# A change to a kernel

A Trainium2 kernel in raw Bass. Each change is traced through the code before it is run; then its result is given, and at the end why.

## The inputs

From the reference program:

~~~python
kernel_name = 'mk_conv_preact_d4_conv_nchw384_r2_9b6290'
~~~

The reference program's inputs, by name, type and shape:

~~~text
x: float32 [16, 192, 32, 32]
L0_conv_w_large: float32 [192, 1, 13, 13]
L0_conv_w_small: float32 [192, 1, 3, 3]
L0_conv_g_l: float32 [192]
L0_conv_b_l: float32 [192]
L0_conv_m_l: float32 [192]
L0_conv_v_l: float32 [192]
L0_conv_g_s: float32 [192]
L0_conv_b_s: float32 [192]
L0_conv_m_s: float32 [192]
L0_conv_v_s: float32 [192]
L0_conv_g_i: float32 [192]
L0_conv_b_i: float32 [192]
L0_conv_m_i: float32 [192]
L0_conv_v_i: float32 [192]
L1_conv_w_qkv: float32 [576, 192]
L1_conv_b_qkv: float32 [576]
L1_conv_w_proj: float32 [192, 192]
L1_conv_b_proj: float32 [192]
L1_conv_bias_table: float32 [49, 6]
L2_conv_W_proj: float32 [416, 192]
L2_conv_b_proj: float32 [416]
L2_conv_A_log: float32 [192, 16]
L2_conv_D: float32 [192]
L2_conv_dt_bias: float32 [192]
L2_conv_W_out: float32 [192, 192]
L2_conv_b_out: float32 [192]
L3_conv_W_proj: float32 [416, 192]
L3_conv_b_proj: float32 [416]
L3_conv_A_log: float32 [192, 16]
L3_conv_D: float32 [192]
L3_conv_dt_bias: float32 [192]
L3_conv_W_out: float32 [192, 192]
L3_conv_b_out: float32 [192]
~~~

## The kernel

This version passes the check below. Parts that the changes do not touch are left out, as marked.

~~~python
import numpy as np
from contextlib import ExitStack
import concourse.bass as bass
from concourse import mybir
F32 = mybir.dt.float32
BF16 = mybir.dt.bfloat16
ALU = mybir.AluOpType
ACT = mybir.ActivationFunctionType
AX = mybir.AxisListType
TAPS, STRIP, STRIPS, IMAGES = 13, 4, 8, 16
ROWS_PER_WINDOW, WINDOWS = 4, 4
J = 16
STEP, QUAD, QUADS = 12, 4, 3
GROUP_CH = 6
# ... lines 15 to 20 stand in the diff
        self.first = isinstance(it, int) and it == 0 and s == 0
    def count(self, per_step, more):
        return self.it * (2 * per_step) + (self.s * per_step + more)
    def channel(self, more):
        return self.it * (2 * STEP) + (self.s * STEP + more)
def conv_layer(nc, tag, x_src, x_dst, w, consts):
    ctx = ExitStack()
    with ctx:
        sb = lambda name, shape, dt=F32: ctx.enter_context(nc.sbuf_tensor(f"{tag}_{name}", shape, dt))
        ps = lambda name, shape: ctx.enter_context(nc.psum_tensor(f"{tag}_{name}", shape, F32))
        sem = lambda name: ctx.enter_context(nc.semaphore(f"{tag}_{name}"))
        PIX = STRIP * 32
        TAP_ROWS = ROWS_PER_WINDOW * TAPS
        COLS = (STRIPS + 3) * IMAGES
        KERNEL = 192 * J
        x = sb("x", [128, 192, PIX])
        toeplitz = [sb(f"toeplitz{i}", [128, STEP, 32, J]) for i in range(2)]
        xn = sb("xn", [128, 2, STEP, PIX])
        strips_t = [sb(f"strips_t{i}", [128, QUAD, COLS]) for i in range(2)]
        w_hi_mid = sb("w_hi_mid", [KT, 192, J], BF16)
        w_low = sb("w_low", [KT, 192, J], BF16)
        select = sb("select", [KT, 32, 128], BF16)
        shift_all = sb("shift_all", [128, 192])
        ident = sb("ident", [128, 128])
        strip_avg = sb("strip_avg", [128, 128])
        stats = sb("stats", [128, 4, 2, 6])
        moments = sb("moments", [128, 4, 2])
        g_mom = sb("g_mom", [128, 4, 2])
        var_eps = sb("var_eps", [128, 4])
        rstd = sb("rstd", [128, 4])
        shift = sb("shift", [128, 4])
# ... lines 52 to 69 stand in the diff
        norm_step, averaged, rstd_made, xn_made = sem("norm_step"), sem("averaged"), sem("rstd_made"), sem("xn_made")
        shifted = sem("shifted")
        stats_seen = sem("stats_seen")
        transposed, strips_made = sem("transposed"), sem("strips_made")
        t_filled, t_drained = sem("t_filled"), sem("t_drained")
        conv_done, added = sem("conv_done"), sem("added")
        PAIRS_OF_STEPS = STEPS // 2
        src = x_src.rearrange("b c h w -> b c (h w)")
        dst = x_dst.rearrange("b c h w -> b c (h w)")
        N_CONSTS = 13
        def schedule(eng, step):
            for s in range(2):
                step(Step(0, s))
            with eng.Fori(1, PAIRS_OF_STEPS - 1) as it:
                for s in range(2):
# ... lines 85 to 90 stand in the diff
            return not is_step(k, STEPS - 1)
        def has_next_pair(k):
            return not (isinstance(k.it, int) and k.it == PAIRS_OF_STEPS - 1)
        def channels(k, first, n):
            c0 = k.channel(first)
            return slice(c0, c0 + n) if isinstance(c0, int) else bass.ds(c0, n)
# ... lines 97 to 108 stand in the diff
                def load(first_pair):
                    for strip in range(STRIPS):
                        c0 = first_pair * (2 * STEP)
                        sl = slice(c0, c0 + 2 * STEP) if isinstance(c0, int) else bass.ds(c0, 2 * STEP)
                        sp.dma_start(x[IMAGES * strip:IMAGES * (strip + 1), sl, :],
                                     src[:, sl, PIX * strip:PIX * (strip + 1)]).then_inc(x_loaded, 16)
                def store(pair):
                    sp.wait_ge(added, pair * (2 * QUADS) + 2 * QUADS)
                    c0 = pair * (2 * STEP)
                    sl = slice(c0, c0 + 2 * STEP) if isinstance(c0, int) else bass.ds(c0, 2 * STEP)
                    for strip in range(STRIPS):
                        sp.dma_start(dst[:, sl, PIX * strip:PIX * (strip + 1)],
                                     x[IMAGES * strip:IMAGES * (strip + 1), sl, :]).then_inc(stored, 16)
                sp.wait_ge(power_made, 2)
# ... lines 123 to 130 stand in the diff
                    store(pair)
                sp.wait_ge(stored, 16 * STRIPS * PAIRS_OF_STEPS)
            @block.tensor
            def _(pe):
                def average(pair):
                    pe.wait_ge(norm_step, pair * 8 + 4)
                    nc.tensor.matmul(out_ps[:, 1, 0:8], strip_avg[:, :], moments[:].rearrange("p a b -> p (a b)"),
                                     start=True, stop=True).then_inc(averaged, 1)
                def transposes(k, q):
                    half, quad = (k.s, q) if q < QUADS else (1 - k.s, 0)
                    slot = (QUADS * k.s + q) % 2
                    if quad == 0:
                        pe.wait_ge(xn_made, k.count(1, 1 if q == 0 else 2))
                    if not (isinstance(k.it, int) and k.it == 0 and QUADS * k.s + q < 2):
                        pe.wait_ge(strips_made, k.count(QUADS, q - 1))
                    for i in range(QUAD):
                        last = nc.tensor.transpose(tr_ps[:, slot, PIX * i:PIX * (i + 1)],
                                                   xn[:, half, QUAD * quad + i, :], ident[:, :])
                    last.then_inc(transposed, 1)
                def build(k, fills):
                    for i in fills:
                        unit = i % 2
                        if k is None:
                            if i >= 2:
                                pe.wait_ge(t_drained, i - 1)
                            cs = slice(0, STEP)
                        else:
                            pe.wait_ge(t_drained, k.count(T_FILLS, T_FILLS + i - 1))
                            cs = channels(k, STEP, STEP)
                        for xi in range(X_PER_FILL):
                            for part, t in enumerate((w_hi_mid, w_low)):
                                last = nc.tensor.matmul(t_ps[:, unit, xi, 0:192],
                                                        select[:, X_PER_FILL * i + xi, :], t[:, cs, :],
                                                        start=(part == 0), stop=(part == 1))
                        last.then_inc(t_filled, 1)
                def convolve(k, q):
                    slot = (QUADS * k.s + q) % 2
                    if q == 0:
                        pe.wait_ge(t_drained, k.count(T_FILLS, T_FILLS))
                    pe.wait_ge(strips_made, k.count(QUADS, q + 1))
                    if not (isinstance(k.it, int) and k.it == 0 and QUADS * k.s + q < 2):
                        pe.wait_ge(added, k.count(QUADS, q - 1))
                    for i in range(QUAD):
                        for o in range(WINDOWS):
                            first = 4 * (WINDOWS - 1 - o)
                            last = nc.tensor.matmul(out_ps[:, slot, PIX * i:PIX * (i + 1)],
                                                    strips_t[slot][:, i, IMAGES * o:IMAGES * o + 128],
                                                    toeplitz[k.s][:, QUAD * q + i, :, first:first + 4],
                                                    start=(o == 0), stop=(o == WINDOWS - 1))
# ... lines 180 to 185 stand in the diff
                            build(k, range(3 * q, min(3 * q + 3, T_FILLS)))
                        if k.s == 0 and q == 1 and has_next_pair(k):
                            if not k.first:
                                pe.wait_ge(added, k.count(QUADS, 0))
                            average(k.it + 1)
                            pe.wait_ge(norm_step, k.it * 8 + 13)
                        convolve(k, q)
                pe.wait_ge(consts_loaded, 16 * N_CONSTS)
                average(0)
                pe.wait_ge(weights_made, 1)
                build(None, range(T_FILLS))
                transposes(Step(0, 0), 0)
                schedule(pe, step)
            @block.scalar
            def _(act):
                def evacuate(k, i):
                    buf = 0 if k is None else 1 - k.s
                    act.wait_ge(t_filled, i + 1 if k is None else k.count(T_FILLS, T_FILLS + i + 1))
                    if k is not None and i == 0 and not k.first:
                        act.wait_ge(conv_done, k.count(QUADS, 0))
                    nc.scalar.activation(
                        toeplitz[buf][:, :, X_PER_FILL * i:X_PER_FILL * (i + 1), :].rearrange("p c x j -> p x c j"),
                        t_ps[:, i % 2, :, 0:192].rearrange("p x (c j) -> p x c j", j=J),
# ... lines 209 to 216 left out
            @block.vector
            def _(dve):
                def norm_stats(pair, cs):
                    dve.wait_ge(x_loaded, pair * (16 * STRIPS) + 16 * STRIPS)
                    for g in range(4):
                        for half in range(2):
                            last = nc.vector.bn_stats(stats[:, g, half, :],
                                                      x[:, cs(GROUP_CH * g + 3 * half, 3), :].rearrange("p c x -> p (c x)"))
                    last.then_inc(norm_step, 1)
                    dve.wait_ge(norm_step, pair * 8 + 1)
                    dve.sem_inc(stats_seen, 1)
                    for g in range(4):
                        last = nc.vector.bn_aggr(moments[:, g, :], stats[:, g, :, :].rearrange("p a b -> p (a b)"))
                    last.then_inc(norm_step, 1)
                    dve.wait_ge(norm_step, pair * 8 + 2)
                    nc.vector.tensor_tensor(g_mom[:, :, 0], moments[:, :, 0], moments[:, :, 0], ALU.mult).then_inc(norm_step, 1)
                    dve.wait_ge(norm_step, pair * 8 + 3)
                    nc.vector.tensor_tensor(moments[:, :, 1], moments[:, :, 1], g_mom[:, :, 0], ALU.add).then_inc(norm_step, 1)
                def norm_finish(pair):
                    dve.wait_ge(averaged, pair + 1)
                    nc.vector.tensor_copy(g_mom[:].rearrange("p a b -> p (a b)"), out_ps[:, 1, 0:8]).then_inc(norm_step, 1)
                    dve.wait_ge(norm_step, pair * 8 + 5)
                    nc.vector.tensor_tensor(var_eps[:, :], g_mom[:, :, 0], g_mom[:, :, 0], ALU.mult).then_inc(norm_step, 1)
                    dve.wait_ge(norm_step, pair * 8 + 6)
                    nc.vector.scalar_tensor_tensor(var_eps[:, :], g_mom[:, :, 1], 1e-5, var_eps[:, :],
                                                   ALU.add, ALU.subtract).then_inc(norm_step, 1)
                    dve.wait_ge(rstd_made, pair + 1)
                    nc.vector.scalar_tensor_tensor(shift[:, :], g_mom[:, :, 0], -1.0, rstd[:, :],
                                                   ALU.mult, ALU.mult).then_inc(norm_step, 1)
                    dve.wait_ge(norm_step, pair * 8 + 8)
                def normalise(pair, half, cs):
                    for g in range(2):
                        gg = 2 * half + g
                        last = nc.vector.tensor_scalar(
                            xn[:, half, GROUP_CH * g:GROUP_CH * (g + 1), :].rearrange("p c x -> p (c x)"),
                            x[:, cs(GROUP_CH * gg, GROUP_CH), :].rearrange("p c x -> p (c x)"),
                            rstd[:, gg:gg + 1], shift[:, gg:gg + 1], ALU.mult, ALU.add)
                    last.then_inc(xn_made, 1)
                def strips(k, q):
                    slot = (QUADS * k.s + q) % 2
                    dve.wait_ge(transposed, k.count(QUADS, q + 1))
                    if not (isinstance(k.it, int) and k.it == 0 and QUADS * k.s + q < 2):
                        dve.wait_ge(conv_done, k.count(QUADS, q - 1))
                    t = tr_ps[:, slot, :].rearrange("p (c m) -> p c m", c=QUAD)
                    nc.vector.tensor_copy(strips_t[slot][0:64, :, 2 * IMAGES:2 * IMAGES + 128], t[64:128, :, :])
                    nc.vector.tensor_copy(strips_t[slot][64:128, :, IMAGES:IMAGES + 128], t[0:64, :, :]).then_inc(strips_made, 1)
                def add(k, q):
                    slot = (QUADS * k.s + q) % 2
                    dve.wait_ge(conv_done, k.count(QUADS, q + 1))
# ... lines 266 to 268 left out
                    nc.vector.tensor_tensor(view, out_ps[:, slot, :].rearrange("p (c x y) -> p c y x", c=QUAD, y=STRIP),
                                            view, ALU.add).then_inc(added, 1)
                def in_pair(k, pairs_on):
                    c0 = k.it * (2 * STEP) + 2 * STEP * pairs_on
                    return lambda a, n: slice(c0 + a, c0 + a + n) if isinstance(c0, int) else bass.ds(c0 + a, n)
                def step(k):
                    nxt = in_pair(k, 1)
                    for q in range(QUADS):
                        if q + 1 < QUADS or has_next(k):
                            strips(k, q + 1)
                        if not (k.first and q == 0):
                            add(k, q - 1)
                        if not has_next_pair(k):
                            continue
                        if k.s == 0 and q == 0:
                            norm_stats(k.it + 1, nxt)
                        if k.s == 0 and q == 1:
                            norm_finish(k.it + 1)
                        if k.s == 1 and q == 0:
# ... lines 288 to 340 stand in the diff
                strips(Step(0, 0), 0)
                schedule(dve, step)
                add(Step(PAIRS_OF_STEPS - 1, 1), 2)
            @block.gpsimd
            def _(pool):
                def power(pair):
                    pool.wait_ge(norm_step, pair * 8 + 7)
# ... lines 348 to 353 stand in the diff
                                            ALU.add).then_inc(shifted, 1)
                def step(k):
                    add_shift(k)
                    if k.s == 0 and has_next_pair(k):
                        power(k.it + 1)
                pool.wait_ge(power_made, 1)
                nc.gpsimd.tensor_tensor(variances[:, :], variances[:, :], minus_half[0:96, :], ALU.pow).then_inc(power_made, 1)
                power(0)
                schedule(pool, step)
class Batch:
    def __init__(self, it, s):
        self.it, self.s = it, s
        self.first = isinstance(it, int) and it == 0 and s == 0
    def count(self, per_batch, more):
        return self.it * (2 * per_batch) + (self.s * per_batch + more)
CHUNK = 96
S_STEPS, S_RING, U_RING = 12, 4, 3
# ... lines 371 to 386 left out
FIRST_FILLS = ["norm", "de.0", "de.1", "de.2", "bc", "bt", "x.0", "x.1", "dx.0", "x.2", "dx.1", "dx.2"]
MAIN_FILLS = flat(fill_order(False, False))
EARLY = len(MAIN_FILLS) - len(flat(fill_order(True, False)))
class Fill:
    def __init__(self, it, per_pair, offset):
        self.number = it * per_pair + offset
# ... lines 393 to 397 left out
def ssm_layers(nc, x_src, x_dst, w2, w3, consts, images):
# ... lines 399 to 402 left out
    with ctx:
        sb = lambda name, shape, dt=F32: ctx.enter_context(nc.sbuf_tensor(f"{tag}_{name}", shape, dt))
        ps = lambda name, shape: ctx.enter_context(nc.psum_tensor(f"{tag}_{name}", shape, F32))
        sem = lambda name: ctx.enter_context(nc.semaphore(f"{tag}_{name}"))
        C, L, HALF = CHUNK, 1024, 512
# ... lines 408 to 410 left out
        xn = sb("xn", [C + 1, 2, 2, HALF])
# ... lines 412 to 453 left out
        x_loaded = sem("x_loaded")
# ... lines 455 to 497 left out
        def fill(n, name):
# ... lines 499 to 502 left out
            offset = len(FIRST_FILLS) - (0 if host.first else EARLY) + host.s * per
            return Fill(host.it, 2 * per, offset + flat(slots(host)).index(name))
        def ring(kind, i):
            return USES.index((kind, i)) % U_RING
        def await_place(eng, n, kind, i):
            use = USES.index((kind, i)) - U_RING
            if use < 0:
                if not n.first:
                    eng.wait_ge(scanned, n.count(SCANS, 2 * use + 2))
            elif USES[use][0] == "u":
                eng.wait_ge(scanned, n.count(SCANS, 2 * USES[use][1] + 2))
            elif n.first:
                eng.wait_ge(scanned, n.count(SCANS, 2 * USES[use - U_RING][1] + 2))
            else:
                eng.wait_ge(out_taken, before(n).count(3, USES[use][1] + 1))
# ... lines 518 to 520 left out
        def await_fill(eng, f):
            eng.wait_ge(filled, f.number + 1)
        def await_drained(eng, f):
            eng.wait_ge(drained, f.number + 1)
        def schedule(eng, prologue, early, late, tail):
# ... lines 526 to 532 left out
            for layer in range(2):
# ... lines 534 to 538 left out
                if last > first:
                    with eng.Fori(first, last) as it:
# ... lines 541 to 555 left out
        with nc.Block() as block:
            @block.sync
            def _(sp):
                def load(n):
                    sp.dma_start(x[:, :, :], image(sources, n).rearrange("(c p) h w -> p c (h w)", p=C)).then_inc(x_loaded, 16)
# ... lines 561 to 574 left out
                def load_c(n, q):
                    if not n.first:
                        sp.wait_ge(c_applied, n.count(S_STEPS, q - 3))
                    for par in range(2):
                        rows = c_dram[n.s].rearrange("(q i a) t -> q a i t", i=2, a=2)[q, par]
                        sp.dma_start(c_rep[64 * par:64 * par + 64, 2 * q:2 * q + 2, :],
                                     rows[None, :, :].to_broadcast([64, 2, L])).then_inc(c_loaded[q], 16)
                def load_delta(n, db):
                    sp.wait_ge(delta_made, n.count(3, db + 1))
                    if db == 2 and not n.first:
                        sp.sem_inc(delta_seen, 1)
                        sp.wait_ge(decay_made, n.count(TILES_S, 0))
                        sp.sem_inc(rep_free, 1)
# ... lines 588 to 591 left out
                def prologue(n):
                    load(n)
# ... lines 594 to 601 left out
                    sp.dma_start(xn[C:C + 1, :, :, :], consts["ones"]).then_inc(consts_loaded, 16)
                    sp.wait_ge(xn_made, 1)
                    load(after(n))
# ... lines 605 to 618 left out
                def late(n):
# ... lines 620 to 622 left out
                    if not is_last(n) and not is_last(m):
                        sp.wait_ge(xn_made, m.count(1, 1))
                        load(after(m))
# ... lines 626 to 628 left out
                    if not is_last(n):
# ... lines 630 to 632 left out
                        sp.sem_inc(c_store_seen, 1)
                        load_c(m, 0)
                        sp.wait_ge(decay_made, n.count(TILES_S, 16))
                        sp.sem_inc(rep_free, 1)
# ... lines 637 to 642 left out
            @block.tensor
            def _(pe):
                def fill_u(n, w):
# ... lines 646 to 651 left out
                    if not (n.first and w < U_RING):
                        await_place(pe, n, "u", w)
                        pe.sem_inc(window_free, 1)
                    for c in range(8):
                        k, g = divmod(c, 2)
                        for r in (2 * win, 2 * win + 1):
                            rows = slice(32 * r, 32 * r + 32)
                            for par in range(2):
                                at = 256 * g + 64 * k
                                made = nc.tensor.matmul(u_ps[64 * par:64 * par + 64, ring("u", w), r - 2 * win, at:at + 64],
                                                        dx_t[rows, n.s, db, k, 64 * g:64 * g + 64],
                                                        b_diag[rows, npq, c, par, :], start=True, stop=True)
                                if c == 7:
                                    made.then_inc(u_filled, 1)
# ... lines 666 to 682 left out
                def project(n, wt, db):
                    pe.wait_ge(xn_made, n.count(1, 1))
                    for ci in range(2):
                        for g in range(2):
                            last = nc.tensor.matmul(scratch[64 * g:64 * g + 64, :], wt[n.layer][:, ci, 64 * db:64 * db + 64],
                                                    xn[:, ci, g, :], start=(ci == 0), stop=(ci == 1))
                    last.then_inc(filled, 1)
                def project_bc(n):
                    pe.wait_ge(xn_made, n.count(1, 1))
                    for ci in range(2):
                        for i in range(4):
                            which, g = divmod(i, 2)
                            last = nc.tensor.matmul(scratch[32 * i:32 * i + 32, :], w_bc[n.layer][:, ci, 32 * which:32 * which + 32],
                                                    xn[:, ci, g, :], start=(ci == 0), stop=(ci == 1))
                    last.then_inc(filled, 1)
                def turn_b(n):
                    pe.wait_ge(bc_kept, n.count(1, 1))
                    pe.sem_inc(rows_seen, 1)
# ... lines 701 to 709 left out
                def project_out(host, n, q):
# ... lines 711 to 716 left out
                    pe.sem_inc(window_free, 1)
                    for db in range(3):
                        for g in range(2):
                            for e in range(2):
                                rows = slice(64 * g, 64 * g + 64)
# ... lines 722 to 775 left out
            @block.scalar
            def _(act):
                def exps(n, s):
# ... lines 779 to 781 left out
                    for npi in range(2):
# ... lines 783 to 785 left out
                        nc.scalar.activation(decay[:, 2 * (s % 2) + npi, :], delta_rep[:, db, :], ACT.Exp,
                                             scale=a_neg[:, n.layer, col:col + 1]).then_inc(decay_made, 1)
# ... lines 788 to 790 left out
                def take_norm(n):
# ... lines 792 to 794 left out
                    nc.scalar.activation(g_neg_mean[:, :], scratch[0:C, 0:2], ACT.Copy, scale=-1.0).then_inc(norm_step, 1)
# ... lines 796 to 801 left out
                    for ci in range(2):
                        last = nc.scalar.activation(var_eps[:, ci:ci + 1], g_mean_sq[:, ci:ci + 1], ACT.Identity,
                                                    scale=-1.0, bias=g_sq_eps[:, ci:ci + 1])
                    last.then_inc(norm_step, 1)
                def normalise(n):
                    act.wait_ge(shift_made, n.count(1, 1))
                    for ci in range(2):
                        for g in range(2):
                            last = nc.scalar.activation(by_lane(xn[0:C, ci, g, :]), of_half(x[:, ci, :], g), ACT.Identity,
                                                        scale=rstd[:, ci:ci + 1], bias=shift[:, ci:ci + 1])
                    last.then_inc(xn_made, 1)
                def take_delta(n, db):
# ... lines 814 to 821 left out
                    nc.scalar.activation(delta[:, db, :], delta[:, db, :], ACT.Exp, scale=-1.0).then_inc(soft_step, 1)
# ... lines 823 to 834 left out
                def take_x(n, db):
                    f = fill(n, f"x.{db}")
                    await_fill(act, f)
                    nc.scalar.activation(in_order(y_sb[:, n.s, db, :]), by_lane(scratch[:, :]), ACT.Copy,
                                         scale=d_skip[n.layer][:, db:db + 1])
# ... lines 840 to 915 left out
            @block.vector
            def _(dve):
                def scan(n, s, win, npi):
# ... lines 919 to 927 left out
                    t = slice(win * HALF, (win + 1) * HALF)
                    u = u_ps[:, ring("u", 2 * s + win), :, :].rearrange("p r (t n) -> p n (r t)", n=2)[:, npi]
                    start = 0.0 if win == 0 else h[:, s % S_RING, npi, HALF - 1:HALF]
                    nc.vector.tensor_tensor_scan(h[:, s % S_RING, npi, t], decay[:, 2 * (s % 2) + npi, t], u, start,
                                                 ALU.mult, ALU.add).then_inc(scanned, 1)
                def channel_stats(n, ci):
                    if ci == 0:
                        dve.wait_ge(x_loaded, n.count(16, 16))
# ... lines 936 to 938 left out
                def channel_moments(n):
                    dve.wait_ge(stats_made, n.count(4, 4))
                    dve.sem_inc(stats_seen, 1)
# ... lines 942 to 944 left out
                def diagonals(n, npq):
# ... lines 946 to 948 left out
                    b = b[:, :, None, :].to_broadcast([128, 16, 32, 2])
                    m = lane[:, :].rearrange("p (j i) -> p j i", i=2)[:, None, :, :].to_broadcast([128, 16, 32, 2])
                    nc.vector.tensor_tensor(b_diag[:, npq].rearrange("p c a (j i) -> p (c a) j i", i=2), b, m,
                                            ALU.mult).then_inc(diag_made, 1)
                def keep_y(n, db):
                    dve.wait_ge(y_summed, n.count(S_STEPS, 4 * db + 4))
                    nc.vector.tensor_tensor(y_sb[:, n.s, db, :], y_ps[:, :], y_sb[:, n.s, db, :], ALU.add).then_inc(y_kept, 1)
                def prologue(n):
# ... lines 957 to 963 left out
                    nc.vector.tensor_scalar(a_neg[:, :, :], a_neg[:, :, :], -1.0, None, ALU.mult).then_inc(consts_made, 1)
# ... lines 965 to 990 left out
            @block.gpsimd
            def _(pool):
                def apply_c(n, s):
# ... lines 994 to 998 left out
                    nc.gpsimd.tensor_tensor(view, view, c_rep[:, 2 * q:2 * q + 2, :], ALU.mult).then_inc(c_applied, 1)
                def power(n):
# ... lines 1001 to 1003 left out
                    nc.gpsimd.tensor_tensor(shift[:, :], g_neg_mean[:, :], rstd[:, :], ALU.mult).then_inc(shift_made, 1)
                def finish_delta(n, db):
                    pool.wait_ge(soft_step, n.count(6, 2 * db + 2))
                    nc.gpsimd.tensor_tensor(delta[:, db, :], relu[:, :], delta[:, db, :], ALU.add).then_inc(delta_made, 1)
                def make_dx(n, db):
# ... lines 1009 to 1016 left out
                    nc.gpsimd.tensor_tensor(view(dx[:, :]), view(x_kept[:, :]), d, ALU.mult).then_inc(dx_made, 1)
                def add_residual(n, q):
# ... lines 1019 to 1021 left out
                    nc.gpsimd.tensor_tensor(x_res[:, q, :], x_res[:, q, :], o_sb[:, q, :], ALU.add).then_inc(res_added, 1)
# ... lines 1023 to 1059 left out
MASK_ROWS = slice(64, 112)
A_FILLS = 59
DEN_AT = (3, 2, 1)
def quadrant(i):
    return slice(HEAD * i, HEAD * (i + 1))
def halo(tile):
# ... lines 1066 to 1068 left out
    return r0, r1, (r1 - r0) * TILE_W, (r1 - r0) * (TILE_W + PAD), (slice(0, PAD) if tx == 0 else slice(TILE_W - PAD, TILE_W))
def tile_at(tile):
    ty, tx = tile
    first = 512 * tx + 128 * ty
    return slice(first, first + 128)
def attention(nc, tag, x_src, x_dst, w, consts, batches):
    L, HALF = 1024, 512
    ctx = ExitStack()
    with ctx:
        sb = lambda name, shape, dt=F32: ctx.enter_context(nc.sbuf_tensor(f"{tag}_{name}", shape, dt))
        ps = lambda name, shape: ctx.enter_context(nc.psum_tensor(f"{tag}_{name}", shape, F32))
        sem = lambda name: ctx.enter_context(nc.semaphore(f"{tag}_{name}"))
        x = sb("x", [CHUNK, 2, L])
        x_res = sb("x_res", [CHUNK, 2, L])
        xn = sb("xn", [CHUNK, 2, L])
# ... lines 1084 to 1133 left out
        x_loaded, res_loaded, out_stored = sem("x_loaded"), sem("res_loaded"), sem("out_stored")
# ... lines 1135 to 1152 left out
        class Use:
            def __init__(self, n, offset):
                self.unit = (A_FILLS * n.s + offset) % 2
                self.number = n.it * (2 * A_FILLS) + (A_FILLS * n.s + offset)
                self.before = n.it * A_FILLS + (A_FILLS * n.s + offset) // 2
# ... lines 1158 to 1178 left out
        def await_all(eng, waits):
            for semaphore, value in waits:
                eng.wait_ge(semaphore, value)
                eng.sem_inc(wait_passed, 1)
        def await_fill(eng, f):
            eng.wait_ge(filled, f.number + 1)
        def await_drained(eng, f):
            eng.wait_ge(drained[f.unit], f.before + 1)
# ... lines 1187 to 1190 left out
        def schedule(eng, prologue, main, tail):
# ... lines 1192 to 1194 left out
            if last_pair > 1:
                with eng.Fori(1, last_pair) as it:
# ... lines 1197 to 1205 left out
        src = x_src.rearrange("b (c p) h w -> b p c (h w)", p=CHUNK)
# ... lines 1207 to 1211 left out
        with nc.Block() as block:
            @block.sync
            def _(sp):
                sp.dma_start(x[:, :, :], src[0]).then_inc(x_loaded, 16)
# ... lines 1216 to 1223 left out
                def load(n):
                    sp.dma_start(x[:, :, :], src[n.count(1, 0)]).then_inc(x_loaded, 16)
                def load_residual(n):
                    sp.dma_start(x_res[:, :, :], src[n.count(1, 0)]).then_inc(res_loaded, 16)
                def move_parts(n):
                    m = after(n)
                    q, k = 0, 1
                    for part, (t, made, k_made, places) in enumerate((
# ... lines 1232 to 1236 left out
                        sp.wait_ge(made, m.count(k_made, k_made))
# ... lines 1238 to 1241 left out
                        for base, out, side in places:
                            for first_row, h0, h1 in ((0 + 128 * side, 0, 4), (256 + 64 * side, 4, 6)):
                                rows = qk_dram[part, first_row:first_row + (h1 - h0) * HEAD, :].rearrange("(h d) t -> d h t", d=HEAD)
                                sp.dma_start(out[m.s][base:base + 32, h0:h1, :], rows).then_inc(part_loaded[part], 16)
# ... lines 1246 to 1260 left out
                def prologue():
                    load_residual(ZERO)
                    sp.wait_ge(xn_made, 1)
                    load(Batch(0, 1))
                    move_parts(None)
                    move_rows(None)
                def main(n):
                    if has(n, 2):
                        sp.wait_ge(xn_made, n.count(1, 2))
                        load(Batch(n.it + 1, n.s))
# ... lines 1271 to 1278 left out
            @block.tensor
            def _(pe):
# ... lines 1281 to 1287 left out
                def project(n):
                    m = after(n)
                    pe.wait_ge(xn_made, m.count(1, 1))
                    for j in range(3):
                        f = project_use(n, j)
                        await_unit(pe, f)
                        for half in range(2):
                            for c in range(2):
                                last = nc.tensor.matmul(work[:, f.unit, half, :], w_qk[:, c, 128 * j:128 * (j + 1)],
                                                        xn[:, c, half * HALF:(half + 1) * HALF],
                                                        start=(c == 0), stop=(c == 1))
                        last.then_inc(filled, 1)
                    for j in range(4):
                        f = project_use(n, 3 + j)
                        await_unit(pe, f)
                        for i in range(2):
                            for c in range(2):
                                last = nc.tensor.matmul(work[:, f.unit, i, 0:192], xn[:, c, tile_at(TILES[2 * j + i])], w_v[:, c, :],
# ... lines 1306 to 1347 left out
                def pass_b(n, g):
# ... lines 1349 to 1353 left out
                    for half in range(2):
                        t = slice(half * HALF, (half + 1) * HALF)
# ... lines 1356 to 1411 left out
            @block.scalar
            def _(act):
                def normalise(m):
# ... lines 1415 to 1418 left out
                    for c in range(2):
                        last = nc.scalar.activation(image(xn[:, c, :]), x[:, c, :].rearrange("p (y s x) -> p s y x", s=2, x=TILE_W), ACT.Identity,
                                                    scale=rstd[:, c:c + 1], bias=shift[:, c:c + 1])
                    last.then_inc(xn_made, 1)
                def take_qk(n):
# ... lines 1424 to 1428 left out
                    for j in range(3):
# ... lines 1430 to 1432 left out
                        nc.scalar.activation(qk1[:, j, :], whole, ACT.Identity, scale=qk_scale[:, j:j + 1],
                                             bias=qk_bias[:, j:j + 1]).then_inc(high_made, 1)
                        nc.scalar.activation(qk[:, j, :], whole, ACT.Identity, scale=qk_scale[:, j:j + 1],
# ... lines 1436 to 1439 left out
                def exps(n, g, i):
# ... lines 1441 to 1449 left out
                    act.sem_inc(drained[f.unit], 1)
# ... lines 1451 to 1463 left out
                def take_rows(n):
# ... lines 1465 to 1470 left out
                    act.sem_inc(drained[f.unit], 1)
# ... lines 1472 to 1497 left out
            @block.vector
            def _(dve):
                def norm_stats(m):
                    k = m.count(7, 0)
                    dve.wait_ge(x_loaded, m.count(16, 16))
                    for i in range(4):
                        c, half = divmod(i, 2)
                        last = nc.vector.bn_stats(stats[:, i, :], x[:, c, half * HALF:(half + 1) * HALF])
                    last.then_inc(norm_step, 1)
                    dve.wait_ge(norm_step, k + 1)
                    dve.sem_inc(stats_seen, 1)
                    for c in range(2):
                        last = nc.vector.bn_aggr(moments[:, c, :], stats[:, 2 * c:2 * c + 2, :].rearrange("p a b -> p (a b)"))
                    last.then_inc(norm_step, 1)
                    dve.wait_ge(norm_step, k + 2)
                    for c in range(2):
                        last = nc.vector.scalar_tensor_tensor(moments[:, c, 1:2], moments[:, c, 0:1],
                                                              moments[:, c, 0:1], moments[:, c, 1:2], ALU.mult, ALU.add)
                    last.then_inc(norm_step, 1)
                def norm_finish(f, m):
# ... lines 1518 to 1522 left out
                    for c in range(2):
                        last = nc.vector.scalar_tensor_tensor(var_eps[:, c:c + 1], g_mom[:, c, 0:1], g_mom[:, c, 0:1],
                                                              g_mom[:, c, 1:2], ALU.mult, ALU.subtract)
                    last.then_inc(norm_step, 1)
                    dve.wait_ge(norm_step, k + 4)
                    nc.vector.tensor_scalar(var_eps[:, :], var_eps[:, :], -1.0, 1e-5, ALU.mult, ALU.add).then_inc(norm_step, 1)
                    dve.wait_ge(rstd_made, m.count(1, 1))
                    nc.vector.scalar_tensor_tensor(shift[:, :], g_mom[:, :, 0], -1.0, rstd[:, :],
                                                   ALU.mult, ALU.mult).then_inc(norm_step, 2)
                def take_v(n):
# ... lines 1533 to 1535 left out
                    for j in range(4):
                        f = project_use(n, 3 + j)
                        await_fill(dve, f)
                        nc.vector.tensor_tensor(v[m.s][:, 2 * j:2 * j + 2, :], work[:, f.unit, :, 0:192],
                                                b_v[:, None, :].to_broadcast([128, 2, 192]), ALU.add).then_inc(drained[f.unit], 1)
# ... lines 1541 to 1548 left out
                def maxima(n):
# ... lines 1550 to 1558 left out
                    for g in range(2):
                        for size, rows in ((0, slice(0, 4, 3)), (1, slice(1, 3, 1))):
# ... lines 1561 to 1569 left out
                    nc.vector.tensor_scalar(m_hi[:], m_max[:], -1.0, None, ALU.mult).then_inc(max_step, 1)
# ... lines 1571 to 1576 left out
                    nc.vector.tensor_tensor(pad_arg[:], pad_arg[:], m_lo[:], ALU.add).then_inc(max_step, 1)
# ... lines 1578 to 1583 left out
                def split_padding(n):
# ... lines 1585 to 1589 left out
                    nc.vector.tensor_tensor(pad_exp[:], pad_exp[:], pad_hi[:], ALU.subtract).then_inc(small_step, 1)
# ... lines 1591 to 1594 left out
                    nc.vector.tensor_tensor(rows4(4), by_group(pad_exp), by_group(pad_hi), ALU.subtract).then_inc(max_step, 2)
                def divide(n, g):
# ... lines 1597 to 1599 left out
                    nc.vector.tensor_tensor(att[:, g, :], att[:, g, :], den[:, :], ALU.mult).then_inc(att_made, 1)
# ... lines 1601 to 1616 left out
                def prologue():
                    norm_stats(ZERO)
                    dve.wait_ge(consts_loaded, 16 * N_CONSTS)
                    nc.vector.tensor_tensor(qk_bias[:, :], qk_bias[:, :], qk_scale[:, :], ALU.mult).then_inc(consts_made, 1)
# ... lines 1621 to 1658 left out
            def _(pool):
                def split(n):
                    m = after(n)
                    for j in range(3):
                        await_drained(pool, project_use(n, j))
                        nc.gpsimd.tensor_tensor(qk[:, j, :], qk[:, j, :], qk1[:, j, :], ALU.subtract).then_inc(rest_made, 1)
# ... lines 1665 to 1667 left out
                    for j in range(3):
                        nc.gpsimd.tensor_tensor(qk3[:, j, :], qk[:, j, :], qk2[:, j, :], ALU.subtract).then_inc(low_made, 1)
# ... lines 1670 to 1683 left out
def shape_constants():
# ... lines 1685 to 1717 left out
    centre = (dx[:, None] == 6) & (5 + np.arange(6)[None, :] == 6 + r[:, None])
    out["centre"] = np.repeat(centre.astype(np.float32), 192, 1)
    rule = np.zeros((116, 4, 63), np.float32)
    for base in (0, 64):
# ... lines 1722 to 1795 left out
~~~

## The check

Each version is built for the chip and then run in the instruction-level simulator with its race detector on. The run must end, and the outputs must be finite and agree with the reference within bounds. A version can fail by a data race, a semaphore race, a deadlock, NaN or inf, wrong values, a read of memory that it has not written, or a refusal by the build. The simulator fills memory that was never written with NaN and refuses most reads of bytes that still belong to an earlier tile.

## Change 1, to the kernel above

~~~diff
--- before.py
+++ after.py
@@ -15,6 +15,8 @@
 STEPS = 192 // STEP
 T_FILLS, X_PER_FILL = 8, 4
 KT = 116
+ROOM = 96
+WEIGHT_BLOCKS = [slice(0, 48), slice(48, 120), slice(120, 192)]
 class Step:
     def __init__(self, it, s):
         self.it, self.s = it, s
@@ -52,18 +54,21 @@
         minus_half = sb("minus_half", [128, 6])
         variances = sb("variances", [96, 6])
         factors_dram = nc.dram_tensor(f"{tag}_factors", [1, 3 * 192], F32).ap()
-        room0 = toeplitz[1][:].rearrange("p c x j -> p (c x j)")
-        room1 = xn[:].rearrange("p a c x -> p (a c x)")
+        room0 = x[:, ROOM + 48:192, :].rearrange("p c x -> p (c x)")
+        room1 = x[:, ROOM + 24:ROOM + 48, :].rearrange("p c x -> p (c x)")
+        room2 = x[:, ROOM:ROOM + 24, :].rearrange("p c x -> p (c x)")
         w_large = room0[0:TAP_ROWS, 0:KERNEL]
         scales = room0[:, KERNEL:KERNEL + 12 * 192]
         w_small = room1[0:TAP_ROWS, 0:6 * 192]
         centre = room1[0:TAP_ROWS, 6 * 192:2 * 6 * 192]
         toeplitz_rule = room1[0:KT, 2304:2304 + 4 * 63]
-        high_f32 = room1[0:TAP_ROWS, 0:KERNEL]
+        high_f32 = room2[0:TAP_ROWS, 0:KERNEL]
         t_ps = ps("t_ps", [128, 2, X_PER_FILL, 256])
         tr_ps = ps("tr_ps", [128, 2, 512])
         out_ps = ps("out_ps", [128, 2, 512])
         consts_loaded, weights_step, power_made = sem("consts_loaded"), sem("weights_step"), sem("power_made")
+        pool_weights_step, pool_weights_made = sem("pool_weights_step"), sem("pool_weights_made")
+        zeroed, scaled, shift_step = sem("zeroed"), sem("scaled"), sem("shift_step")
         variances_loaded = sem("variances_loaded")
         factors_stored, factors_loaded = sem("factors_stored"), sem("factors_loaded")
         weights_made, x_loaded, stored = sem("weights_made"), sem("x_loaded"), sem("stored")
@@ -85,6 +90,34 @@
                     step(Step(it, s))
             for s in range(2):
                 step(Step(PAIRS_OF_STEPS - 1, s))
+        kinds = scales.rearrange("p (k b c) -> p k b c", k=4, b=3)
+        g_scale, mean, offset, factor = (kinds[:, i] for i in range(4))
+        def weight_block(ops, eng, block, steps, made):
+            cs = WEIGHT_BLOCKS[block]
+            n = cs.stop - cs.start
+            by_j = lambda t, js: t.rearrange("p (j c) -> p j c", j=js)[:, :, cs]
+            scale = lambda branch, js: g_scale[0:TAP_ROWS, branch, None, cs].to_broadcast([TAP_ROWS, js, n])
+            full = w_large.rearrange("p (j c) -> p c j", j=J)[:, cs]
+            rest = high_f32.rearrange("p (c j) -> p c j", j=J)[:, cs]
+            some = by_j(w_large, J)[:, 5:11]
+            small_sum = by_j(w_small, 6)
+            base = 0 if block < 2 else 6
+            ops.tensor_tensor(small_sum, small_sum, scale(1, 6), ALU.mult)
+            ops.tensor_tensor(by_j(centre, 6), by_j(centre, 6), scale(2, 6), ALU.mult)
+            ops.tensor_tensor(by_j(w_large, J), by_j(w_large, J), scale(0, J), ALU.mult).then_inc(steps, 1)
+            eng.wait_ge(steps, base + 1)
+            ops.tensor_tensor(small_sum, small_sum, by_j(centre, 6), ALU.add).then_inc(steps, 1)
+            eng.wait_ge(steps, base + 2)
+            ops.tensor_tensor(some, some, small_sum, ALU.add).then_inc(steps, 1)
+            eng.wait_ge(steps, base + 3)
+            ops.tensor_copy(w_hi_mid[0:TAP_ROWS, cs], full).then_inc(steps, 1)
+            eng.wait_ge(steps, base + 4)
+            ops.tensor_tensor(rest, full, w_hi_mid[0:TAP_ROWS, cs], ALU.subtract).then_inc(steps, 1)
+            eng.wait_ge(steps, base + 5)
+            ops.tensor_copy(w_hi_mid[64:64 + TAP_ROWS, cs], rest)
+            ops.tensor_copy(w_low[0:TAP_ROWS, cs], rest).then_inc(steps, 1)
+            eng.wait_ge(steps, base + 6)
+            ops.tensor_tensor(w_low[0:TAP_ROWS, cs], rest, w_low[0:TAP_ROWS, cs], ALU.subtract).then_inc(made, 1)
         def is_step(k, number):
             return isinstance(k.it, int) and 2 * k.it + k.s == number
         def has_next(k):
@@ -97,12 +130,15 @@
         with nc.Block() as block:
             @block.sync
             def _(sp):
+                sp.dma_start(variances[:, :], w["variances"]).then_inc(variances_loaded, 16)
+                for strip in range(STRIPS):
+                    sp.dma_start(x[IMAGES * strip:IMAGES * (strip + 1), 0:2 * STEP, :],
+                                 src[:, 0:2 * STEP, PIX * strip:PIX * (strip + 1)]).then_inc(x_loaded, 16)
                 for r in range(ROWS_PER_WINDOW):
                     sp.dma_start(w_large[TAPS * r:TAPS * (r + 1), :].rearrange("p (j c) -> p j c", j=J),
                                  w["large"][3 - r:3 - r + J].rearrange("j x c -> x j c")).then_inc(consts_loaded, 16)
                     sp.dma_start(w_small[TAPS * r:TAPS * (r + 1), :].rearrange("p (j c) -> p j c", j=6),
                                  w["small"][8 - r:8 - r + 6].rearrange("j x c -> x j c")).then_inc(consts_loaded, 16)
-                sp.dma_start(variances[:, :], w["variances"]).then_inc(variances_loaded, 16)
                 for t, a in ((scales[:, 0:9 * 192], w["scales"]), (centre, consts["centre"]), (toeplitz_rule, consts["toeplitz_rule"]),
                              (ident[:], consts["ident"]), (strip_avg[:], consts["strip_avg"])):
                     sp.dma_start(t, a).then_inc(consts_loaded, 16)
@@ -123,8 +159,13 @@
                 sp.dma_start(factors_dram[0, :].rearrange("(p k) -> p k", k=6), variances[:, :]).then_inc(factors_stored, 16)
                 sp.wait_ge(factors_stored, 16)
                 sp.dma_start(scales[:, 9 * 192:12 * 192], factors_dram[:, :].to_broadcast([128, 3 * 192])).then_inc(factors_loaded, 16)
-                load(0)
-                with sp.Fori(1, PAIRS_OF_STEPS) as pair:
+                first_of_room = ROOM // (2 * STEP)
+                with sp.Fori(1, first_of_room) as pair:
+                    sp.wait_ge(x_loaded, pair * (16 * STRIPS))
+                    load(pair)
+                sp.wait_ge(weights_made, 1)
+                sp.wait_ge(pool_weights_made, 2)
+                with sp.Fori(first_of_room, PAIRS_OF_STEPS) as pair:
                     sp.wait_ge(x_loaded, pair * (16 * STRIPS))
                     load(pair)
                 with sp.Fori(0, PAIRS_OF_STEPS) as pair:
@@ -180,6 +221,8 @@
                     last.then_inc(conv_done, 1)
                 def step(k):
                     for q in range(QUADS):
+                        if is_step(k, 1) and q == QUADS - 1:
+                            pe.wait_ge(pool_weights_made, 2)
                         if q + 1 < QUADS or has_next(k):
                             transposes(k, q + 1)
                         if has_next(k):
@@ -288,53 +331,32 @@
                             normalise(k.it + 1, 0, nxt)
                         if k.s == 1 and q == 2:
                             normalise(k.it + 1, 1, nxt)
+                cs0 = lambda a, n: slice(a, a + n)
                 def prepare():
-                    kinds = scales.rearrange("p (k b c) -> p k b c", k=4, b=3)
-                    g, m, b, factor = (kinds[:, i] for i in range(4))
                     nc.vector.memset(minus_half[:, :], -0.5)
                     nc.vector.memset(w_hi_mid[:, :, :], 0.0)
-                    nc.vector.memset(w_low[:, :, :], 0.0)
+                    nc.vector.memset(w_low[:, :, :], 0.0).then_inc(zeroed, 1)
                     for t in strips_t:
                         nc.vector.memset(t[:, :, :], 0.0)
                     dve.wait_ge(variances_loaded, 16)
                     nc.vector.tensor_scalar(variances[:, :], variances[:, :], 1e-5, None, ALU.add).then_inc(power_made, 1)
+                    norm_stats(0, cs0)
                     dve.wait_ge(consts_loaded, 16 * N_CONSTS)
                     for xo in range(32):
                         nc.vector.tensor_copy(select[:, xo, :].rearrange("p (r x) -> p r x", r=4),
                                               toeplitz_rule.rearrange("p (r u) -> p r u", r=4)[:, :, 31 - xo:63 - xo])
                     dve.wait_ge(factors_loaded, 16)
-                    nc.vector.tensor_tensor(g, g, factor, ALU.mult).then_inc(weights_step, 1)
-                    dve.wait_ge(weights_step, 1)
-                    scale = lambda branch, js: g[0:TAP_ROWS, branch, None, :].to_broadcast([TAP_ROWS, js, 192])
-                    by_j = lambda t, js: t.rearrange("p (j c) -> p j c", j=js)
-                    nc.vector.tensor_tensor(m, m, g, ALU.mult)
-                    nc.vector.tensor_tensor(by_j(w_small, 6), by_j(w_small, 6), scale(1, 6), ALU.mult)
-                    nc.vector.tensor_tensor(by_j(centre, 6), by_j(centre, 6), scale(2, 6), ALU.mult)
-                    nc.vector.tensor_tensor(by_j(w_large, J), by_j(w_large, J), scale(0, J), ALU.mult).then_inc(weights_step, 1)
-                    dve.wait_ge(weights_step, 2)
-                    nc.vector.tensor_tensor(b, b, m, ALU.subtract)
-                    nc.vector.tensor_tensor(w_small, w_small, centre, ALU.add).then_inc(weights_step, 1)
-                    dve.wait_ge(weights_step, 3)
-                    nc.vector.tensor_tensor(shift_all[:, :], b[:, 0, :], b[:, 1, :], ALU.add)
-                    some = w_large[:, 5 * 192:11 * 192]
-                    nc.vector.tensor_tensor(some, some, w_small, ALU.add).then_inc(weights_step, 1)
-                    dve.wait_ge(weights_step, 4)
-                    nc.vector.tensor_tensor(shift_all[:, :], shift_all[:, :], b[:, 2, :], ALU.add)
-                    full = w_large.rearrange("p (j c) -> p c j", j=J)
-                    rest = high_f32.rearrange("p (c j) -> p c j", j=J)
-                    nc.vector.tensor_copy(w_hi_mid[0:TAP_ROWS], full).then_inc(weights_step, 1)
-                    dve.wait_ge(weights_step, 5)
-                    nc.vector.tensor_tensor(rest, full, w_hi_mid[0:TAP_ROWS], ALU.subtract).then_inc(weights_step, 1)
-                    dve.wait_ge(weights_step, 6)
-                    nc.vector.tensor_copy(w_hi_mid[64:64 + TAP_ROWS], rest)
-                    nc.vector.tensor_copy(w_low[0:TAP_ROWS], rest).then_inc(weights_step, 1)
-                    dve.wait_ge(weights_step, 7)
-                    nc.vector.tensor_tensor(w_low[0:TAP_ROWS], rest, w_low[0:TAP_ROWS], ALU.subtract).then_inc(weights_step, 1)
-                    dve.wait_ge(weights_step, 8)
-                    dve.sem_inc(weights_made, 1)
+                    nc.vector.tensor_tensor(g_scale, g_scale, factor, ALU.mult).then_inc(scaled, 1)
+                    dve.wait_ge(scaled, 1)
+                    nc.vector.tensor_tensor(mean, mean, g_scale, ALU.mult).then_inc(shift_step, 1)
+                    dve.wait_ge(shift_step, 1)
+                    nc.vector.tensor_tensor(offset, offset, mean, ALU.subtract).then_inc(shift_step, 1)
+                    dve.wait_ge(shift_step, 2)
+                    nc.vector.tensor_tensor(shift_all[:, :], offset[:, 0, :], offset[:, 1, :], ALU.add).then_inc(shift_step, 1)
+                    dve.wait_ge(shift_step, 3)
+                    nc.vector.tensor_tensor(shift_all[:, :], shift_all[:, :], offset[:, 2, :], ALU.add).then_inc(shift_step, 1)
+                    weight_block(nc.vector, dve, 0, weights_step, weights_made)
                 prepare()
-                cs0 = lambda a, n: slice(a, a + n)
-                norm_stats(0, cs0)
                 norm_finish(0)
                 normalise(0, 0, cs0)
                 normalise(0, 1, cs0)
@@ -348,6 +370,8 @@
                     nc.gpsimd.tensor_tensor(rstd[:, :], var_eps[:, :], minus_half[:, 0:4], ALU.pow).then_inc(rstd_made, 1)
                 def add_shift(k):
                     pool.wait_ge(xn_made, k.count(1, 1))
+                    if k.first:
+                        pool.wait_ge(shift_step, 4)
                     cs = channels(k, 0, STEP)
                     view = x[:, cs, :]
                     nc.gpsimd.tensor_tensor(view, view, shift_all[:, cs, None].to_broadcast([128, STEP, PIX]),
~~~

### Trace

1. Hunks in order.
   - Constants `ROOM = 96` and `WEIGHT_BLOCKS`, three channel slices.
   - Scratch views: `room0`, `room1` and `room2` now lie in `x` instead of `toeplitz[1]` and `xn`. Five new semaphores: `pool_weights_step`, `pool_weights_made`, `zeroed`, `scaled`, `shift_step`.
   - New helper `weight_block(ops, eng, block, steps, made)` and the named views `g_scale, mean, offset, factor`.
   - Sync queue: the variances and pair 0 of `x` load first, then the constants.
   - Sync queue: `load(0)` goes. Pairs 1 to 3 load, then two waits, then pairs 4 to 7.
   - Tensor queue: a wait on `pool_weights_made` at step 1, `q == 2`.
   - Vector `prepare`: the weight work shrinks to block 0, the shift work gets its own semaphore, and `norm_stats(0, cs0)` moves inside.
   - Pool `add_shift`: a wait on `shift_step` 4 for the first step.

2. Sizes of the rooms. `PIX` is 4*32 = 128.
   - `room0` is channels 144 to 191: 48*128 = 6144 floats. `w_large` takes 0:3072 and `scales` takes 3072:5376. Both fit.
   - `room1` is channels 120 to 143: 3072 floats. `w_small` takes 0:1152, `centre` 1152:2304, the rule 2304:2556. They fit.
   - `room2` is channels 96 to 119: 3072 floats, exactly `high_f32`.
   No SBUF tensor grows.

3. Do early `x` loads overwrite the rooms? Pair p covers channels 24p to 24p+23. `first_of_room = 96 // 24 = 4`, so `Fori(1, 4)` reaches channel 95 at most, just below `room2`. Pairs 4 to 7 come after the two waits. Block 0's last scratch reads precede its `weights_made` increment. The overlay is guarded as far as those waits go.

4. Constant count: four rows times two DMAs, plus five, is 13 = `N_CONSTS`. Pair 0 increments `x_loaded` by 8*16 = 128, which is what `norm_stats(0, ...)` needs. `sp.wait_ge(x_loaded, pair * (16 * STRIPS))` asks 128, 256 and 384 before pairs 1, 2 and 3, so an increment cannot be credited to the wrong pair.

5. Does the vector block 0 run to its end? `scaled` reaches 1 and is waited for at 1. `shift_step` climbs 1, 2, 3, 4, with waits at 1, 2, 3 between dependent operations, so each same-engine read after write has its semaphore; the Trainium skill's VectorE page says the pipeline drain alone does not give that. Inside `weight_block` with `base` 0, `steps` rises 1 to 6, each increment preceding its wait. The last instruction increments `weights_made` to 1. Block 0 covers channels 0 to 47.

6. Does the first stretch of the other engines proceed?
   - The power chain: `memset(minus_half)` precedes the `tensor_scalar` that increments `power_made`, and the pool waits for 1, then raises it to 2. The sync queue's `power_made` 2 is met, so factors are stored and loaded.
   - `average(0)` waits `norm_step` 4, which `norm_stats(0, cs0)` supplies in `prepare`. `norm_finish(0)` follows `prepare()` in the vector queue and needs `averaged` 1; the tensor queue reaches that after `consts_loaded` without needing the weights.
   - `build(None, ...)` waits `weights_made` 1 and reads channels 0 to 11. During steps 0 and 1 the builds read channels 12 to 23 and 24 to 35, all inside block 0.
   - Pool `add_shift` at the first step waits `shift_step` 4, which arrives.
   All of this moves.

7. Who supplies `pool_weights_made`? The sync queue has `sp.wait_ge(weights_made, 1)` then `sp.wait_ge(pool_weights_made, 2)`. The tensor queue has `pe.wait_ge(pool_weights_made, 2)` when `is_step(k, 1) and q == QUADS - 1`. Two increments are expected. The helper increments its argument `made`, and `base = 0 if block < 2 else 6` suits blocks 1 and 2 sharing one step semaphore on one engine. The question is where those calls stand.

8. The calls to `weight_block`: the diff holds one, `weight_block(nc.vector, dve, 0, weights_step, weights_made)`. The pool section after the change is `power`, `add_shift`, `step`, and then the printed lines `pool.wait_ge(power_made, 1)`, the `ALU.pow` on `variances`, `power(0)`, `schedule(pool, step)`. The last hunk changes only `add_shift`. No pool call with block 1 or 2 appears there.

9. Could an omitted line hold it? The omitted parts of `conv_layer` are 209 to 216 in the scalar section and 266 to 268 inside the vector `add`. They are untouched by the change, and both `weight_block` and `pool_weights_made` are names the change introduces, so an untouched line cannot use them. `pool_weights_step` likewise has no user, and `zeroed` is incremented with nobody waiting: the consumers the pool's part would have provided are absent. `pool_weights_made` therefore stays at 0.

10. Consequence by hand.
    - Sync: loads pairs 0 to 3, passes `weights_made` 1, then stops at `pool_weights_made` 2. Pairs 4 to 7 are never loaded and no store is issued, since the store loop follows on the same queue.
    - Tensor: step 0 runs fully; step 1 runs `q` 0 and 1, then stops at `q == 2` before `transposes`.
    - Vector: in step 1 at `q == 1` it takes `strips(k, 2)`, whose transpose was issued at `q == 1`, but at `q == 2` it needs the transpose from the stopped tensor `q == 2`. It stops too, and scalar and pool follow.
    Every engine is blocked, and no queue can raise the semaphore.

11. Something earlier? Channels 48 to 191 of `w_hi_mid` and `w_low` would stay zero and give wrong values, but the tensor queue halts before reading them. The memset of `w_hi_mid` and its later writes are on one vector queue with semaphore waits between. Pool reads `minus_half` only after `power_made` or `norm_step`. No unordered pair shows up ahead of the stop.

12. Weighing: the missing increments of `pool_weights_made` are certain on every schedule and met in the first pair of steps. The zero weight columns are never reached. The forecast is a hang on that semaphore.

Verdict before the run: it deadlocks (chance of passing: 2 in 100).

### Result

The version deadlocked.

~~~text
DeadlockException: Deadlock detected!
simulate(): machine quiescent with 8 timeline(s) still parked — deadlock:
  The program has branches, so an instruction said to be still to come may never run.
  Core 0: PE is stuck at I-710 (EventSemaphore, just before kernel.py:188): l0_pool_weights_made (Sem104) is 0 and must be >= 2. Nothing found on this core adds to it.
  Core 0: SP is stuck at I-181 (RegisterMove): l0_pool_weights_made (Sem104) is 0 and must be >= 2. Nothing found on this core adds to it.
  Core 0: PL is stuck at I-1973 (TensorTensor, kernel.py:370): l0_norm_step (Sem114) is 16 and must be >= 23. DVE I-1756 (BNStats, kernel.py:266) would add 1, but comes 30 instructions after I-1654, where DVE is stuck; 7 more instructions would add to it.
  Core 0: DVE is stuck at I-1654 (EventSemaphore, just before kernel.py:304): l0_transposed (Sem120) is 6 and must be >= 7. PE I-714 (Matmult, kernel.py:188) would add 1, but comes 4 instructions after I-710, where PE is stuck; 11 more instructions would add to it.
  Core 0: ACT is stuck at I-1392 (Activation, kernel.py:249): l0_t_filled (Sem122) is 22 and must be >= 23. PE I-723 (Matmult, kernel.py:203) would add 1, but comes 12 instructions after I-710, where PE is stuck; 25 more instructions would add to it.
~~~

## Trying a fix

Steps 7 to 10 found it: PE and SP both wait for `l0_pool_weights_made` (Sem104) at 0, needing 2, and nothing adds to it. The pool queue needs `weight_block` calls for blocks 1 and 2, behind `zeroed` and `scaled`, and before `schedule`.

~~~diff
--- before.py
+++ after.py
@@ -384,4 +384,8 @@
                 nc.gpsimd.tensor_tensor(variances[:, :], variances[:, :], minus_half[0:96, :], ALU.pow).then_inc(power_made, 1)
                 power(0)
+                pool.wait_ge(zeroed, 1)
+                pool.wait_ge(scaled, 1)
+                for block in (1, 2):
+                    weight_block(nc.gpsimd, pool, block, pool_weights_step, pool_weights_made)
                 schedule(pool, step)
 class Batch:
~~~

Two calls raise `pool_weights_made` to 2, and their step waits 1 to 6 and 7 to 12 match `base`. `zeroed` orders the memsets, `scaled` orders the constants and scales, and blocks cover disjoint channels. Placed after `power(0)`, they need nothing from the stopped queues. Remaining risks are a build refusal of a mixed-dtype Pool operation and a race over interleaved scratch or the later loads into the rooms. Chance of passing: 87 in 100.

The patched version passed the check.

The run confirms that the two calls raise `pool_weights_made` to 2 and that no second fault shows in the simulator; the patched version was not run on a chip. The patch cures the fault. Both blocks precede the pool's first `add_shift`. The try's "before `schedule`" is one choice and not a need: by the code, the calls could also follow that first `add_shift`, since it waits only for `xn_made` and `shift_step`, which the vector queue raises without these blocks. The forecast's "they need nothing from the stopped queues" is false: `zeroed` and `scaled` come from the vector queue, which raises them in `prepare`, before its stop.

## Why change 1 failed

A wait for at least 2 cannot pass on a semaphore that no instruction increments. That rule comes from the code and the message.

Before the change no engine waited for a second engine's share of the weights. The vector queue converted all 192 channels in `prepare` and then ran `dve.sem_inc(weights_made, 1)`, the single increment that the tensor queue's `pe.wait_ge(weights_made, 1)` asked for. By the code, a chip would hang too (not run).

The trace in hindsight. The forecast was right. Steps 7 to 9 decided it, and they hold. Step 10's stops agree with the message: `transposed` 6 is one transpose before the steps, three in step 0 and two in step 1, and `t_filled` 22 is 8 first fills, 8 in step 0 and 6 in step 1. The failing run settles that nothing else failed first in the simulator, and the patched version's pass that nothing was hidden there behind the stop. Step 9 used left-out lines only by excluding them, soundly.

To carry over. When a change moves part of a computation to another engine and adds waits for it, find the call that makes each new semaphore's increments and count them against the waited value; here a helper defined for three blocks was called for one.
